# A change to a kernel

A Trainium2 kernel in raw Bass. Each change is traced through the code before it is run; then its result is given, and at the end why.

## The inputs

From the reference program:

~~~python
kernel_name = 'mk_gnn_ffn_d4_gnn_r16_c24d12'
~~~

The reference program's inputs, by name, type and shape:

~~~text
x: float32 [3125, 256]
src: int32 [53125]
dst: int32 [53125]
edge_attr_64: float32 [53125, 64]
edge_weight: float32 [53125]
L0_gnn_W: float32 [256, 256]
L0_gnn_b: float32 [256]
L0_gnn_a_src: float32 [1, 8, 32]
L0_gnn_a_trg: float32 [1, 8, 32]
L0_ffn_Wr: float32 [256, 8]
L0_ffn_br: float32 [8]
L0_ffn_W1: float32 [8, 256, 512]
L0_ffn_b1: float32 [8, 512]
L0_ffn_W2: float32 [8, 512, 256]
L0_ffn_b2: float32 [8, 256]
L0_ffn_gamma: float32 [256]
L0_ffn_beta: float32 [256]
L1_gnn_weight: float32 [256, 256]
L1_ffn_router_w1: float32 [256, 128]
L1_ffn_router_b1: float32 [128]
L1_ffn_router_w2: float32 [128, 6]
L1_ffn_router_b2: float32 [6]
L1_ffn_expert_w1: float32 [6, 256, 256]
L1_ffn_expert_b1: float32 [6, 256]
L1_ffn_expert_w2: float32 [6, 256, 256]
L1_ffn_expert_b2: float32 [6, 256]
L1_ffn_expert_w3: float32 [6, 256, 256]
L1_ffn_expert_b3: float32 [6, 256]
L2_gnn_W1: float32 [256, 256]
L2_gnn_b1: float32 [256]
L2_gnn_W2: float32 [256, 256]
L2_gnn_b2: float32 [256]
L2_gnn_W3: float32 [256, 256]
L2_gnn_b3: float32 [256]
L2_ffn_router_w: float32 [32, 256]
L2_ffn_router_b: float32 [32]
L2_ffn_W1: float32 [32, 256, 64]
L2_ffn_b1: float32 [32, 64]
L2_ffn_W2: float32 [32, 64, 256]
L2_ffn_b2: float32 [32, 256]
L3_gnn_W1: float32 [320, 256]
L3_gnn_b1: float32 [256]
L3_gnn_W2: float32 [256, 256]
L3_gnn_b2: float32 [256]
L3_gnn_Wg: float32 [320, 256]
L3_gnn_bg: float32 [256]
L3_gnn_gamma: float32 [256]
L3_gnn_beta: float32 [256]
L3_ffn_gamma: float32 [256]
L3_ffn_beta: float32 [256]
L3_ffn_Wr: float32 [256, 8]
L3_ffn_br: float32 [8]
L3_ffn_W1: float32 [8, 256, 512]
L3_ffn_b1: float32 [8, 512]
L3_ffn_W2: float32 [8, 512, 256]
L3_ffn_b2: float32 [8, 256]
~~~

## The kernel

This version passes the check below. Parts that the changes do not touch are left out, as marked.

~~~python
from contextlib import ExitStack
import concourse.bass as bass
from concourse import mybir
F32 = mybir.dt.float32
I32 = mybir.dt.int32
F32R = mybir.dt.float32r
ALU = mybir.AluOpType
ACT = mybir.ActivationFunctionType
X = mybir.AxisListType.X
RMAX = bass.bass_isa.ReduceOp.max
P = 128
NT = 25
# ... lines 13 to 18 left out
D = 256
KD = D // 128
RING = 5
# ... lines 22 to 44 left out
        self.sem = sem
        self.base = 0
    def at(self, n):
        return n + self.base
    def passed(self, n):
        self.base += n
class Signals:
    def __init__(self, sig):
        self.loaded = sig("loaded")
        self.chain = sig("chain")
        self.act_step = sig("act_step")
        self.pe_step = sig("pe_step")
        self.pool_step = sig("pool_step")
        self.gate_pool = sig("gate_pool")
        self.gate_act = sig("gate_act")
        self.gate_pe = sig("gate_pe")
        self.rows_ready = sig("rows_ready")
# ... lines 62 to 67 stand in the diff
        self.agg_ready = sig("agg_ready")
        self.added = sig("added")
        self.staged = sig("staged")
        self.tile_ready = sig("tile_ready")
        self.hid_ready = sig("hid_ready")
        self.hid_done = sig("hid_done")
        self.y_ready = sig("y_ready")
        self.y_done = sig("y_done")
        self.pre_ready = sig("pre_ready")
        self.relu_done = sig("relu_done")
        self.gpre_done = sig("gpre_done")
        self.gate_done = sig("gate_done")
        self.core_ready = sig("core_ready")
        self.msg_done = sig("msg_done")
# ... lines 82 to 99 left out
class Chain:
    def __init__(self, eng, steps):
        self.eng = eng
        self.steps = steps
        self.count = 0
    def mark(self, ins):
        self.count += 1
        ins.then_inc(self.steps.sem, 1)
    def wait(self):
        self.eng.wait_ge(self.steps.sem, self.steps.at(self.count))
# ... lines 110 to 116 left out
def rounds(eng, count, body):
    for i in range(count):
# ... lines 119 to 122 left out
def build_in(nc, io, out, ctx):
    def sb(name, shape, dt=F32, c=ctx):
        return c.enter_context(nc.sbuf_tensor(name, shape, dt))
    def sig(name):
        return Signal(ctx.enter_context(nc.semaphore(name)))
    TSMAX = max(2 * NT + 8, NT + 32) - 1
    xres = sb("xres", [P, NT, D])
# ... lines 130 to 141 left out
    small = sb("small", [P, 8, NT])
    ps = ctx.enter_context(nc.psum_tensor("ps", [128, 8, 512], F32))
# ... lines 144 to 197 left out
    def count_cells(dve):
# ... lines 199 to 208 left out
        nc.vector.tensor_tensor_scan(times_seen[:], again, ones[:, 0:1].to_broadcast([128, RUN]), 0.0, ALU.mult, ALU.add).then_inc(ch.sem, 1)
        nc.vector.tensor_tensor(found, found, trash, ALU.subtract).then_inc(ch.sem, 1)
# ... lines 211 to 228 left out
    def count_loops(dve, c0):
# ... lines 230 to 236 left out
        nc.vector.tensor_scalar(near, near, ROUND, float(CW + 1), ALU.subtract, ALU.mult).then_inc(ch.sem, 1)
# ... lines 238 to 246 left out
        def _(pool):
            count_edges(pool, many)
    def normalize(tag, src, gamma=None, beta=None, to_xn=False, to_featT=False, table=None, scale=None, add_to_x=False, count=0):
        with ExitStack() as c:
            gb = sb(tag + "_gb", [P, 2, D], F32, c) if gamma is not None else None
            mean2, diff, m2, var, sd, rstd, mean = (small[:, k, :] for k in range(7))
# ... lines 253 to 255 left out
            with nc.Block() as block:
# ... lines 257 to 259 left out
                def _(sp):
                    if gamma is not None:
                        sp.dma_start(gb[:, 0, :], gamma.partition_broadcast(P)).then_inc(g.loaded.sem, 16)
                        sp.dma_start(gb[:, 1, :], beta.partition_broadcast(P)).then_inc(g.loaded.sem, 16)
# ... lines 264 to 272 left out
                def _(dve):
# ... lines 274 to 280 left out
                    nc.vector.tensor_tensor(diff, stats[:, :, 1], stats[:, :, 4], ALU.subtract).then_inc(ch.sem, 1)
# ... lines 282 to 286 left out
                    nc.vector.scalar_tensor_tensor(var, var, D / 4.0, m2, ALU.mult, ALU.add).then_inc(g.pool_step.sem, 1)
                    dve.wait_ge(g.pool_step.sem, g.pool_step.at(1))
                    nc.vector.tensor_scalar(var, var, 1.0 / D, EPS, ALU.mult, ALU.add).then_inc(ch.sem, 1)
                    dve.wait_ge(g.act_step.sem, g.act_step.at(1))
                    nc.vector.reciprocal(rstd, sd).then_inc(g.pool_step.sem, 1)
                    dve.wait_ge(g.pool_step.sem, g.pool_step.at(2))
                    if scale is not None:
                        nc.vector.tensor_tensor(rstd, rstd, scale[:], ALU.mult).then_inc(g.pool_step.sem, 1)
                        dve.wait_ge(g.pool_step.sem, g.pool_step.at(3))
# ... lines 296 to 318 left out
                    def add_lot(i, first):
# ... lines 320 to 322 left out
                        for j in range(RING):
                            n = RING * i + j
                            nc.vector.tensor_scalar(stage[0:P, j, 0:D], src[:, bass.ds(n, 1), :].rearrange("p a d -> p (a d)"), mean[:, bass.ds(n, 1)],
                                                    rstd[:, bass.ds(n, 1)], ALU.subtract, ALU.mult).then_inc(ch.sem, 1)
                        lot = stage[0:P, :, 0:D]
                        for q, op in ((0, ALU.mult), (1, ALU.add)):
                            dve.wait_ge(ch.sem, ch.at(c0 + RING + q))
                            nc.vector.tensor_tensor(lot, lot, gb[:, q:q + 1, :].to_broadcast([P, RING, D]), op).then_inc(ch.sem, 1)
# ... lines 331 to 335 left out
                def _(act):
                    act.wait_ge(g.chain.sem, g.chain.at(PRE))
                    nc.scalar.activation(sd, var, ACT.Sqrt).then_inc(g.act_step.sem, 1)
                    def body(i, first):
                        for j in range(RING):
# ... lines 341 to 344 left out
                            if to_featT:
                                act.wait_ge(g.turned.sem, g.turned.at(n + 1))
                                nc.scalar.copy(featT[:, :, bass.ds(P * n, P)],
                                               ps[:, j, 0:KD * P].rearrange("p (k t) -> p k t", k=KD)).then_inc(g.evicted.sem, 1)
# ... lines 349 to 351 left out
                def _(pe):
                    def body(i, first):
                        for j in range(RING):
                            n = RING * i + j
                            pe.wait_ge(g.rows_ready.sem, g.rows_ready.at(n + 1))
                            if not first:
                                pe.wait_ge(g.evicted.sem, g.evicted.at(n - RING + 1))
# ... lines 359 to 375 left out
    NLOT = NT // RING
    def lot_of(i):
        return range(RING * i, RING * (i + 1))
    def moments(chain, i, src):
        lot = slice(RING * i, RING * (i + 1))
# ... lines 381 to 383 left out
        chain.wait()
        chain.mark(nc.vector.tensor_tensor(diff, stats[:, lot, 1], stats[:, lot, 4], ALU.subtract))
        chain.mark(nc.vector.tensor_tensor(m2, stats[:, lot, 2], stats[:, lot, 5], ALU.add))
        chain.wait()
        chain.mark(nc.vector.scalar_tensor_tensor(var, diff, D / 4.0, diff, ALU.mult, ALU.mult))
        chain.mark(nc.vector.scalar_tensor_tensor(mean, diff, -0.5, stats[:, lot, 1], ALU.mult, ALU.add))
        chain.wait()
        nc.vector.tensor_tensor(var, var, m2, ALU.add).then_inc(g.var_ready.sem, 1)
    def deviation(act, i, done, twice=False):
        lot = slice(RING * i, RING * (i + 1))
        grow, plus = ((1.0 + EPS) / D, eps2) if twice else (1.0 / D, eps1)
        act.wait_ge(g.var_ready.sem, g.var_ready.at(done + 1))
        nc.scalar.activation(small[:, 4, lot], small[:, 0, lot], ACT.Sqrt, bias=plus[:], scale=grow).then_inc(g.sd_ready.sem, 1)
    def scales(dve, chain, i, done, offset=True, by=None):
        lot = slice(RING * i, RING * (i + 1))
        mean, sd, rstd, nb = (small[:, k, lot] for k in range(3, 7))
        dve.wait_ge(g.sd_ready.sem, g.sd_ready.at(done + 1))
        chain.mark(nc.vector.reciprocal(rstd, sd))
        chain.wait()
        if by is not None:
            chain.mark(nc.vector.tensor_tensor(rstd, rstd, by[:, lot], ALU.mult))
            chain.wait()
        if offset:
            nc.vector.scalar_tensor_tensor(nb, mean, -1.0, rstd, ALU.mult, ALU.mult).then_inc(g.scaled.sem, 1)
    def row_of(act, t, src, lots_done):
        if t % RING == 0:
            act.wait_ge(g.scaled.sem, g.scaled.at(lots_done + 1))
        nc.scalar.activation(xn[:, t, :], src(t), ACT.Identity, bias=small[:, 6, t:t + 1], scale=small[:, 5, t:t + 1]).then_inc(g.xn_copied.sem, 1)
# ... lines 412 to 415 left out
    def turn_row(pe, t, bank):
        pe.wait_ge(g.xn_copied.sem, g.xn_copied.at(t + 1))
        if t >= 2:
            pe.wait_ge(g.evicted.sem, g.evicted.at(t - 1))
# ... lines 420 to 422 left out
    def turned_row(act, t, bank):
        act.wait_ge(g.turned.sem, g.turned.at(t + 1))
        nc.scalar.copy(featT[:, :, P * t:P * (t + 1)], ps[:, bank + t % 2, 0:KD * 128].rearrange("p (k t) -> p k t", k=KD)).then_inc(g.evicted.sem, 1)
# ... lines 426 to 518 left out
    def begin(hst, own, shift, top, zeros, sums):
# ... lines 520 to 526 left out
        mean2, diff, m2, var, sd, rstd, mean = (small[:, k, :] for k in range(7))
        with ExitStack() as c:
# ... lines 529 to 534 left out
            part = sb("part", [128, 2], F32, c)
# ... lines 536 to 545 left out
            count = [0]
# ... lines 547 to 576 left out
                    def mark(ins):
                        count[0] += 1
                        ins.then_inc(ch.sem, 1)
                        return count[0]
# ... lines 581 to 753 left out
    def att_pass(own, hst, shift, top, sums, zeros):
        LOTS = AL
        with ExitStack() as c:
            R = LOTS * ER
# ... lines 758 to 775 left out
                def _(pool):
                    gathers(pool, t_att, rows, R, g.msg_done)
# ... lines 778 to 956 left out
                def _(pool):
                    gathers(pool, table, rows, GR, g.agg_ready)
# ... lines 959 to 972 left out
                def _(act):
                    for l in range(NL):
                        if l >= KEPT:
                            act.wait_ge(slot_stored[l % KEPT].sem, slot_stored[l % KEPT].at(16 * (l // KEPT)))
                        act.wait_ge(g.pre_ready.sem, g.pre_ready.at(2 * l + 2))
                        nc.scalar.copy(kept[:, l % KEPT], ps[:, AB:AB + 2, :]).then_inc(g.hid_done.sem, 1)
# ... lines 979 to 1047 left out
                def _(pool):
                    nc.gpsimd.partition_all_reduce(top[:, 1, 0:1], top[:, 0, 0:1], EC, RMAX).then_inc(g.pool_step.sem, 1)
                @block.vector
                def _(dve):
                    nc.vector.tensor_tensor(flat(own), flat(own), flat(shift), ALU.subtract).then_inc(g.chain.sem, 1)
                @block.scalar
                def _(act):
                    act.wait_ge(g.chain.sem, g.chain.at(1))
                    nc.scalar.activation(flat(own), flat(own), ACT.Exp)
                    act.wait_ge(g.pool_step.sem, g.pool_step.at(1))
                    nc.scalar.activation(flat(shift), flat(shift), ACT.Exp, bias=top[0:P, 1, 0:1], scale=-1.0).then_inc(g.act_step.sem, 1)
                @block.vector
                def _(dve):
                    dve.wait_ge(g.act_step.sem, g.act_step.at(1))
                    nc.vector.scalar_tensor_tensor(flat(shift), flat(shift), 1e-10, flat(own), ALU.mult, ALU.add)
# ... lines 1063 to 1066 left out
                def _(dve):
                    nc.vector.tensor_scalar(deg[:, 1, :], deg[:, 0, :], 1.0, None, ALU.add).then_inc(g.chain.sem, 1)
                    dve.wait_ge(g.act_step.sem, g.act_step.at(1))
                    nc.vector.reciprocal(dinv[:], deg[:, 0, :]).then_inc(g.chain.sem, 1)
                @block.scalar
                def _(act):
                    act.wait_ge(g.chain.sem, g.chain.at(1))
                    nc.scalar.activation(deg[:, 0, :], deg[:, 1, :], ACT.Sqrt).then_inc(g.act_step.sem, 1)
            g.chain.passed(2), g.act_step.passed(1)
    def finish_sums(rw1, rb1, rw2, rb2, rh, L, E, many):
        RH = 128
        AB, ABANKS, ZB, HB, LB = 0, 3, 3, 5, 7
# ... lines 1079 to 1084 left out
                def _(pool):
                    count_edges(pool, many)
                @block.sync
                def _(sp):
                    sp.dma_start(w[:], halves(io["L1_gnn_weight"])).then_inc(g.loaded.sem, 16)
                    sp.dma_start(rw1[:], halves(io["L1_ffn_router_w1"])).then_inc(g.loaded.sem, 16)
                    sp.dma_start(rw2[:], io["L1_ffn_router_w2"]).then_inc(g.loaded.sem, 16)
                    sp.dma_start(rb2[:], io["L1_ffn_router_b2"].partition_broadcast(P)).then_inc(g.loaded.sem, 16)
                    with nc.allow_non_contiguous_dma(reason="128 numbers"):
                        sp.dma_start(rb1[:], io["L1_ffn_router_b1"].rearrange("(p a) -> p a", a=1)).then_inc(g.loaded.sem, 16)
                    store_rows(sp)
# ... lines 1096 to 1166 left out
    def convolutions():
        LAYERS = 3
        NQ = len(QUARTERS)
# ... lines 1170 to 1172 left out
        with ExitStack() as c:
# ... lines 1174 to 1185 left out
            def part(q, half):
# ... lines 1187 to 1207 left out
            with nc.Block() as block:
                @block.gpsimd
                def _(pool):
                    nc.gpsimd.iota(featT[:, 0, 0:N], [[1, N]], base=0, channel_multiplier=0, allow_small_or_imprecise_dtypes=True).then_inc(g.pool_step.sem, 1)
                    for l, q, s, n in all_halves():
                        pool.wait_ge(g.high_kept.sem, g.high_kept.at(n + 1))
                        nc.gpsimd.tensor_tensor(low[:, n % HR, :], source(l)[:, s, :], high[:, n % HR, :].bitcast(F32), ALU.subtract).then_inc(g.low_kept.sem, 1)
# ... lines 1215 to 1234 left out
                def _(pe):
# ... lines 1236 to 1274 left out
                    def weigh(l, q, i):
                        n = tile_number(l, q, i)
                        pe.wait_ge(g.loaded.sem, g.loaded.at(32 * (l + 1)))
                        pe.wait_ge(g.evicted.sem, g.evicted.at(4 * (NQ * l + q + 1)))
# ... lines 1279 to 1284 left out
                    for l in range(LAYERS):
                        for q in range(NQ):
                            before = (l, q - 1) if q > 0 else (l - 1, NQ - 1)
# ... lines 1288 to 1316 left out
                def _(dve):
                    def shared_low(l):
                        dve.wait_ge(g.shared_kept.sem, g.shared_kept.at(2 * l + 1))
                        nc.vector.tensor_tensor(shared[:, 1, :], ps[:, 4, 0:D], shared[:, 0, :].bitcast(F32), ALU.subtract).then_inc(g.shared_kept.sem, 1)
                    def keep(l, q):
                        c0 = QUARTERS[q][0] * P
                        dve.wait_ge(g.closed.sem, g.closed.at(NQ * l + q + 1))
                        for k in range(KD):
                            for half in range(2):
                                at = part(q, half)
                                nc.vector.tensor_copy(featT[:, k, c0 + at.start:c0 + at.stop], ps[:, bank(q, k, half), 0:at.stop - at.start]).then_inc(g.evicted.sem, 1)
                    dve.wait_ge(g.pool_step.sem, g.pool_step.at(1))
# ... lines 1329 to 1331 left out
                    for l in range(LAYERS):
                        shared_low(l)
                        for q, (t0, nt) in enumerate(QUARTERS):
                            keep(l, q)
                            for i in range(nt):
# ... lines 1337 to 1346 left out
                                else:
                                    nc.vector.tensor_tensor(xres[:, t, :], xres[:, t, :], h[:, n % 4, :], ALU.add).then_inc(g.chain.sem, 1)
        for n, sem in enumerate(wload):
# ... lines 1350 to 1365 left out
    def collect_and_project(place, gated):
        with ExitStack() as c:
# ... lines 1368 to 1371 left out
            ZB, HB, HBANKS = 0, 2, 6
            NL = 4
            with nc.Block() as block:
                @block.gpsimd
                def _(pool):
                    for t in range(NT):
                        nc.gpsimd.indirect_dma_start(out=y[:, t // RING, t % RING, :], out_offset=None, in_=t_slot,
                                                     in_offset=bass.IndirectOffsetOnAxis(ap=place[:, 0, t:t + 1], axis=0)).then_inc(gath[t // RING].sem, 16)
                @block.sync
                def _(sp):
# ... lines 1382 to 1390 left out
                    for j in range(RING):
                        sp.wait_ge(store[j].sem, store[j].at(16 * NLOT))
                @block.tensor
                def _(pe):
                    def project(t):
                        pe.wait_ge(g.evicted.sem, g.evicted.at(t + 1))
# ... lines 1397 to 1408 left out
                def _(dve):
# ... lines 1410 to 1415 left out
                    for i in range(NLOT):
                        dve.wait_ge(gath[i].sem, gath[i].at(16 * RING))
                        for j, t in enumerate(lot_of(i)):
                            nc.vector.scalar_tensor_tensor(xres[:, t, :], y[:, i % YR, j, :], 0.0, xres[:, t, :], ALU.max, ALU.add).then_inc(g.used.sem, 1)
# ... lines 1420 to 1426 left out
                        scales(dve, chain, i, i)
                    for t in range(RING * (NLOT - 2), NT):
                        biased(t)
                    marked.append(chain.count)
                @block.scalar
                def _(act):
                    for i in range(NLOT):
                        deviation(act, i, i)
                        for t in lot_of(i):
                            row_of(act, t, lambda t: xres[:, t, :], i)
                            if t >= 1:
                                turned_row(act, t - 1, ZB)
                    turned_row(act, NT - 1, ZB)
        g.chain.passed(marked.pop()), g.loaded.passed(16 * NL), g.used.passed(NT), g.hid_done.passed(NT), g.hid_ready.passed(NT)
        g.xn_copied.passed(NT), g.turned.passed(NT), g.evicted.passed(NT), g.var_ready.passed(NLOT), g.sd_ready.passed(NLOT), g.scaled.passed(NLOT)
        for s in store:
            s.passed(16 * NLOT)
        for i in range(NLOT):
            gath[i].passed(16 * RING)
    def edge_gated(gated, gb, gcol, bcol, wr, br):
        w1g, w2, b2, eaT = gated
        GE = 2 * ER
        with ExitStack() as c:
# ... lines 1450 to 1472 left out
            with nc.Block() as block:
                @block.gpsimd
                def _(pool):
                    def offset(n):
# ... lines 1477 to 1481 left out
                        nc.gpsimd.tensor_tensor(xres[:, t, :], xres[:, t, :], gb[:, 1, :], ALU.add)
                    for n in range(NCH):
# ... lines 1484 to 1495 left out
                        offset(n)
                @block.sync
                def _(sp):
# ... lines 1499 to 1502 left out
                    sp.dma_start(gb[:, 1, :], io["L3_gnn_beta"].partition_broadcast(P)).then_inc(g.experts_in.sem, 16)
                    sp.dma_start(gb[:, 0, :], io["L3_gnn_gamma"].partition_broadcast(P)).then_inc(g.experts_in.sem, 16)
# ... lines 1505 to 1509 left out
                    for l in range(ER, NL):
                        sp.wait_ge(g.pre_ready.sem, g.pre_ready.at(2 * (l - ER) + 2))
                        attributes_in(sp, eaT, l, 1)
                        sp.wait_ge(g.msg_done.sem, g.msg_done.at(2 * (ER * (l - ER) + 1) + 2))
                        early_products_in(l)
                @block.tensor
                def _(pe):
# ... lines 1517 to 1523 left out
                    def turn_pre(n, i, j, first):
# ... lines 1525 to 1527 left out
                        mm.then_inc(g.tile_ready.sem, 1)
# ... lines 1529 to 1533 left out
                    def agg(n, i, j, first):
                        pe.wait_ge(g.msg_done.sem, g.msg_done.at(2 * n + 2))
# ... lines 1536 to 1542 left out
                def _(act):
                    def relu(n, i, j, first):
                        act.wait_ge(g.tile_ready.sem, g.tile_ready.at(n + 1))
# ... lines 1546 to 1562 left out
                def _(dve):
# ... lines 1564 to 1566 left out
                    def gpre(n, i, j, first):
# ... lines 1568 to 1571 left out
                        if not first:
                            dve.wait_ge(g.msg_done.sem, g.msg_done.at(2 * (n - GE + 1)))
# ... lines 1574 to 1576 left out
                    def biased(n, i, j, first):
# ... lines 1578 to 1580 left out
                        nc.vector.tensor_tensor(msg[:, j, :], ps[:, j, 0:D], b2[:], ALU.add).then_inc(g.msg_done.sem, 1)
                    def gated(n, i, j, first):
                        s = j
                        dve.wait_ge(g.msg_done.sem, g.msg_done.at(2 * n + 1))
                        dve.wait_ge(g.gate_done.sem, g.gate_done.at(n + 1))
                        nc.vector.tensor_tensor(msg[:, s, :], msg[:, s, :], pre_of(n)[:, D:2 * D], ALU.mult).then_inc(g.msg_done.sem, 1)
# ... lines 1587 to 1590 left out
                        dve.wait_ge(g.agg_ready.sem, g.agg_ready.at(n + 1))
                        dve.wait_ge(g.added.sem, g.added.at(n + 1))
                        f = featT[:, :, bass.ds(b, EC)]
                        nc.vector.tensor_tensor(f, f, ps[:, j, 0:KD * EC].rearrange("p (k t) -> p k t", k=KD), ALU.add).then_inc(g.added.sem, 1)
                    steps(dve, NCH, GE, [(1, biased), (4, gpre), (1, gated), (0, add)])
        for j in range(2 * GE):
            gath[j].passed(16 * (NCH // 2 // GE))
        attributes_passed()
        for j in range(ER):
            early_in[j].passed(16 * ((NL - j + ER - 1) // ER))
        gated_w_in.passed(16 * GATED_WEIGHTS), g.experts_in.passed(16 * NF), g.added.passed(1 + NCH), g.msg_done.passed(2 * NCH)
        for s in (g.tile_ready, g.relu_done, g.gate_done, g.core_ready, g.agg_ready):
            s.passed(NCH)
        g.pre_ready.passed(NCH // 2), g.gpre_done.passed(NCH // 2)
# ... lines 1605 to 1612 stand in the diff
                    store_rows(sp)
                @block.tensor
                def _(pe):
                    def sums_back(t):
                        if t >= RING:
                            pe.wait_ge(g.msg_done.sem, g.msg_done.at(t - RING + 1))
                        for k in range(KD):
                            mm = nc.tensor.transpose(ps[:, t % RING, k * 128:(k + 1) * 128], featT[:, k, P * t:P * (t + 1)], ident[:])
                        mm.then_inc(g.tile_ready.sem, 1)
                    def logits(t):
                        pe.wait_ge(g.evicted.sem, g.evicted.at(t + 1))
# ... lines 1624 to 1656 stand in the diff
                @block.scalar
                def _(act):
                    def turned_rows(t):
                        act.wait_ge(g.turned.sem, g.turned.at(t + 1))
# ... lines 1661 to 1680 stand in the diff
        marks = []
        t3 = lambda k: work[:, k * T * E:(k + 1) * T * E].rearrange("p (t e) -> p t e", e=E)
        v2 = lambda k: work[:, 6 * T * E + (k - 6) * T:6 * T * E + (k - 5) * T]
        bc = lambda ap: ap.unsqueeze(2).to_broadcast([P, T, E])
        ie = iota[:, 0:E].unsqueeze(1).to_broadcast([P, T, E])
        with nc.Block() as block:
            count = [0]
            if many:
                meanwhile(block, many)
            @block.vector
            def _(dve):
                def link(ins):
                    count[0] += 1
                    ins.then_inc(ch.sem, 1)
                    dve.wait_ge(ch.sem, ch.at(count[0]))
                def exp_of(ap):
                    marks.append((count[0], ap))
                    dve.wait_ge(g.act_step.sem, g.act_step.at(len(marks)))
                def softmax(a):
                    link(nc.vector.tensor_reduce(v2(6), a, X, ALU.max))
                    link(nc.vector.tensor_tensor(a, a, bc(v2(6)), ALU.subtract))
# ... lines 1702 to 1719 left out
                for k in range(picks):
# ... lines 1721 to 1730 left out
                    if k + 1 < picks:
                        link(nc.vector.tensor_scalar(t3(1), t3(2 + k), -3e38, None, ALU.mult))
                        link(nc.vector.tensor_tensor(t3(4), t3(2 + k), a, ALU.mult))
                        link(nc.vector.tensor_tensor(a, a, t3(4), ALU.subtract))
                        link(nc.vector.tensor_tensor(a, a, t3(1), ALU.add))
                if picks == 2:
                    link(nc.vector.tensor_tensor(v2(9), v2(9), v2(8), ALU.subtract))
# ... lines 1738 to 1744 left out
            def _(act):
                for at, ap in marks:
                    act.wait_ge(ch.sem, ch.at(at))
                    nc.scalar.activation(ap, ap, ACT.Exp).then_inc(g.act_step.sem, 1)
        ch.passed(count[0]), g.act_step.passed(len(marks))
    def norm_route(w, bias, L, E):
# ... lines 1751 to 1753 left out
        with nc.Block() as block:
            @block.sync
            def _(sp):
                sp.dma_start(w, halves(io["L2_ffn_router_w"])).then_inc(g.loaded.sem, 16)
                sp.dma_start(bias, io["L2_ffn_router_b"].partition_broadcast(P)).then_inc(g.loaded.sem, 16)
                store_rows(sp)
            @block.tensor
            def _(pe):
                def unread(columns):
                    nc.tensor.matmul(ps[:, UB, 0:columns], ident[:], xres[:, 0:2, :].rearrange("p t d -> p (t d)")[:, 0:columns], start=True, stop=True)
# ... lines 1764 to 1766 left out
                def logits(t):
                    pe.wait_ge(g.evicted.sem, g.evicted.at(t + 1))
# ... lines 1769 to 1779 left out
            def _(dve):
                chain = Chain(dve, g.chain)
                moments(chain, 0, lambda t: xres[:, t, :])
                for i in range(NLOT):
                    if i + 1 < NLOT:
                        moments(chain, i + 1, lambda t: xres[:, t, :])
                    scales(dve, chain, i, i, offset=False)
                    for t in lot_of(i):
                        nc.vector.tensor_scalar(xn[:, t, :], xres[:, t, :], small[:, 3, t:t + 1], small[:, 5, t:t + 1], ALU.subtract, ALU.mult).then_inc(g.xn_copied.sem, 1)
                dve.wait_ge(g.y_ready.sem, g.y_ready.at(1))
                for b in range(banks):
                    ts = slice(b * per_bank, min(NT, (b + 1) * per_bank))
                    n = ts.stop - ts.start
                    nc.vector.tensor_tensor(L[:, ts, :], ps[0:P, LB + b, 0:n * E].rearrange("p (t e) -> p t e", e=E),
                                            bias.unsqueeze(1).to_broadcast([P, n, E]), ALU.add)
                marked.append(chain.count)
            @block.scalar
            def _(act):
                deviation(act, 0, 0)
                for i in range(NLOT):
                    if i + 1 < NLOT:
                        deviation(act, i + 1, i + 1)
                    for t in lot_of(i):
                        turned_row(act, t, ZB)
        g.chain.passed(marked.pop()), g.loaded.passed(32), g.y_ready.passed(1)
        g.xn_copied.passed(NT), g.turned.passed(NT), g.evicted.passed(NT), g.var_ready.passed(NLOT), g.sd_ready.passed(NLOT)
    def two_experts(w1, b1, w2, bias, acc):
# ... lines 1807 to 1809 left out
        with ExitStack() as c:
            hid = sb("f0_hid", [128, E, F, BT * P], F32, c)
            gb = sb("f0_gb", [P, 2, D], F32, c)
# ... lines 1813 to 1818 left out
            def var_number(b, second):
                return made.index((b, second)) + 1
            rooted = [p for b in range(LAST + 1) for p in ([(b - 2, 1)] if b >= 2 else []) + ([(b - 1, 0)] if b >= 1 else [])]
            rooted += [(LAST - 1, 1), (LAST, 0), (LAST, 1)]
            def sd_number(b, second):
                return rooted.index((b, second)) + 1
            with nc.Block() as block:
                meanwhile(block, TWO_COUNTS)
                @block.sync
                def _(sp):
                    sp.dma_start(gb[:, 0, :], io["L0_ffn_gamma"].partition_broadcast(P)).then_inc(g.loaded.sem, 16)
                    sp.dma_start(gb[:, 1, :], io["L0_ffn_beta"].partition_broadcast(P)).then_inc(g.loaded.sem, 16)
                    store_rows(sp)
                    for j in range(RING):
                        sp.wait_ge(store[j].sem, store[j].at(16 * NLOT))
# ... lines 1834 to 1860 left out
                def _(act):
                    def spread(number):
                        b, second = number // 2, number % 2
                        act.wait_ge(g.var_ready.sem, g.var_ready.at(var_number(b, second)))
                        nc.scalar.activation(small[:, 4, lot(b)], small[:, 0, lot(b)], ACT.Sqrt, bias=eps1[:], scale=1.0 / D).then_inc(g.sd_ready.sem, 1)
                    def rows(b):
                        act.wait_ge(g.scaled.sem, g.scaled.at(b + 1))
                        for t in tiles_of(b):
                            nc.scalar.activation(xn[:, t, :], xres[:, t, :], ACT.Identity, bias=small[:, 6, t:t + 1], scale=small[:, 5, t:t + 1]).then_inc(g.xn_copied.sem, 1)
# ... lines 1870 to 1888 left out
                def _(dve):
                    chain = Chain(dve, g.chain)
                    dve.wait_ge(g.loaded.sem, g.loaded.at(32))
                    def moments_of(b, src):
# ... lines 1893 to 1895 left out
                        chain.wait()
                        chain.mark(nc.vector.tensor_tensor(diff, stats[:, lot(b), 1], stats[:, lot(b), 4], ALU.subtract))
                        chain.mark(nc.vector.tensor_tensor(m2, stats[:, lot(b), 2], stats[:, lot(b), 5], ALU.add))
                        chain.wait()
                        chain.mark(nc.vector.scalar_tensor_tensor(var, diff, D / 4.0, diff, ALU.mult, ALU.mult))
                        chain.mark(nc.vector.scalar_tensor_tensor(mean, diff, -0.5, stats[:, lot(b), 1], ALU.mult, ALU.add))
                        chain.wait()
                        nc.vector.tensor_tensor(var, var, m2, ALU.add).then_inc(g.var_ready.sem, 1)
                    def reciprocals(b, second):
                        dve.wait_ge(g.sd_ready.sem, g.sd_ready.at(sd_number(b, second)))
                        chain.mark(nc.vector.reciprocal(small[:, 5, lot(b)], small[:, 4, lot(b)]))
                        chain.wait()
                    def prepared(b):
# ... lines 1909 to 1911 left out
                        chain.wait()
# ... lines 1913 to 1918 left out
                    def residual(b):
# ... lines 1920 to 1922 left out
                        chain.wait()
                        for j, t in enumerate(tiles_of(b)):
                            chain.mark(nc.vector.scalar_tensor_tensor(xres[:, t, :], scaled[:, j, :], small[:, 5, t:t + 1], xres[:, t, :], ALU.mult, ALU.add))
                        chain.wait()
                        moments_of(b, xres)
                    def offsets(b):
                        reciprocals(b, 1)
                        nc.vector.scalar_tensor_tensor(small[:, 6, lot(b)], small[:, 3, lot(b)], -1.0, small[:, 5, lot(b)], ALU.mult, ALU.mult).then_inc(g.scaled.sem, 1)
# ... lines 1931 to 1948 left out
    def dispatch(tag, E, picks, work, take_row, put_row, expert, leads, TS, loads, many=0, place=None, wake=0):
# ... lines 1950 to 1952 left out
        with ExitStack() as c:
# ... lines 1954 to 1959 left out
            before = running.rearrange("p e t -> p t e")
# ... lines 1961 to 1980 left out
            count = [0]
            with nc.Block() as block:
                @block.sync
                def _(sp):
                    with nc.allow_non_contiguous_dma(reason="bias columns"):
                        for d, s in loads:
                            sp.dma_start(d, s).then_inc(g.experts_in.sem, 16)
                    for s in store:
                        sp.wait_ge(s.sem, s.at(16 * NLOT))
                @block.gpsimd
                def _(pool):
                    nc.gpsimd.memset(whole(CUTS), 1.0).then_inc(g.cut_marks.sem, 1)
                    pool.wait_ge(g.cut_marks.sem, g.cut_marks.at(1))
                    nc.gpsimd.memset(cmp[:, :, 0:1], 0.0).then_inc(g.cut_marks.sem, 1)
                    count_edges(pool, many)
                @block.scalar
                def _(act):
                    for q, lot in enumerate(lots):
                        act.wait_ge(g.tile_found.sem, g.tile_found.at(q + 1))
                        for m in lot:
                            nc.scalar.activation(by_tile_hot[:, m, :], by_tile_hot[:, m, :].bitcast(F32), ACT.Identity, scale=flat(ids)[:, m:m + 1]).then_inc(g.numbered.sem, 1)
# ... lines 2002 to 2019 left out
                def _(dve):
                    def link(ins):
                        count[0] += 1
                        ins.then_inc(g.chain.sem, 1)
                        dve.wait_ge(g.chain.sem, g.chain.at(count[0]))
# ... lines 2025 to 2084 left out
    def expert_tiles(E, TS, take_row, put_row, expert, leads, LD, hidden, last, every=0, affine=None, wake=0):
        stays = put_row is None
        NH = len(hidden)
        R = 4
# ... lines 2089 to 2093 left out
        cut = Carver(featT[:].rearrange("p k n -> p (k n)"))
# ... lines 2095 to 2109 left out
        TB = lambda j: j % 2
        HB = lambda l, j: 2 + 2 * l + j % 2
# ... lines 2112 to 2114 left out
        with nc.Block() as block:
# ... lines 2116 to 2139 left out
            def _(sp):
                def weights_in(l):
                    expert_of = tile_experts(sp, nc.sync, l)
                    def f(n, i, j, first):
                        e = expert_of(n, j)
                        if not (first and j < R):
                            sp.wait_ge(product[l].sem, product[l].at(n - R + 1))
                        sp.dma_start(w[l][:, j % R], hidden[l][1][bass.ds(e, 1)].rearrange("e (k p) f -> p (e k) f", p=128)).then_inc(wload[R * l + j % R].sem, 16)
                    return f
                steps(sp, TS, RI, [(leads[l], weights_in(l)) for l in range(NH)])
# ... lines 2150 to 2191 left out
            def _(act):
# ... lines 2193 to 2197 left out
                def rectify(l):
                    wide, column, func = hidden[l][0], hidden[l][2], hidden[l][3]
                    expert_of = tile_experts(act, nc.scalar, l)
                    def f(n, i, j, first):
# ... lines 2202 to 2205 left out
                        for q in range(0, wide, 128):
                            m = min(128, wide - q)
                            done = nc.scalar.activation(inT[l + 1][0:m, j % R, q // 128, :], ps[0:m, HB(l, j), q:q + P], func, bias=column(e, q // 128)[0:m])
# ... lines 2209 to 2218 left out
            def _(dve):
                dve.wait_ge(g.experts_in.sem, g.experts_in.at(16 * LD))
                def scale_in(n, i, j, first):
# ... lines 2222 to 2224 left out
                    for k in range(KD):
                        done = nc.vector.tensor_scalar(inT[0][:, j % R, k, :], ps[:, TB(j), k * P:(k + 1) * P], affine[0][:, k:k + 1], affine[1][:, k:k + 1], ALU.mult, ALU.add)
                    done.then_inc(g.evicted.sem, 1)
                def rectify(l):
                    wide, column = hidden[l][0], hidden[l][2]
                    expert_of = tile_experts(dve, nc.vector, l)
                    def f(n, i, j, first):
# ... lines 2232 to 2235 left out
                        for q in range(0, wide, 128):
                            m = min(128, wide - q)
                            done = nc.vector.tensor_scalar(inT[l + 1][0:m, j % R, q // 128, :], ps[0:m, HB(l, j), q:q + P], column(e, q // 128)[0:m], 0.0, ALU.add, ALU.max)
# ... lines 2239 to 2279 left out
            def _(sp):
                load_back(sp, y, 2)
                for i in range(NLOT):
                    sp.wait_ge(g.used.sem, g.used.at(2 * RING * (i + 1)))
                    sp.dma_start(result[i * RING * P:(i + 1) * RING * P, :].rearrange("(t p) d -> p t d", p=P), xres[:, RING * i:RING * (i + 1), :]).then_inc(g.loaded.sem, 16)
                sp.wait_ge(g.loaded.sem, g.loaded.at(16 * NLOT))
            @block.vector
            def _(dve):
                for i in range(NLOT):
                    add_back(dve, i, y, pw)
# ... lines 2290 to 2295 left out
                def _(pool):
                    count_edges(pool, RUN)
                @block.sync
                def _(sp):
                    load_back(sp, y, 2)
                @block.vector
                def _(dve):
                    chain = Chain(dve, g.chain)
                    for i in range(NLOT):
                        add_back(dve, i, y, pw)
                        dve.wait_ge(g.used.sem, g.used.at(2 * RING * (i + 1)))
                        moments(chain, i, lambda t: xres[:, t, :])
                        scales(dve, chain, i, i, by=dinv)
                    marked.append(chain.count)
                @block.scalar
                def _(act):
                    for i in range(NLOT):
                        deviation(act, i, i)
                        for t in lot_of(i):
                            row_of(act, t, lambda t: xres[:, t, :], i)
# ... lines 2316 to 2337 left out
                def _(sp):
                    sp.dma_start(wr[:], halves(io["L0_ffn_Wr"])).then_inc(g.loaded.sem, 16)
                    sp.dma_start(br[:], io["L0_ffn_br"].partition_broadcast(P)).then_inc(g.loaded.sem, 16)
                @block.vector
                def _(dve):
                    nc.vector.tensor_reduce(mean[:, :, P:P + 1], featT[:, :, 0:REAL], X, ALU.add).then_inc(g.chain.sem, 1)
                    wait_chain(dve, 1)
                    nc.vector.tensor_scalar(mean[:, :, P:P + 1], mean[:, :, P:P + 1], 1.0 / REAL, None, ALU.mult).then_inc(g.chain.sem, 1)
                    wait_chain(dve, 2)
                    nc.vector.tensor_copy(mean[:, :, 0:P], mean[:, :, P:P + 1].to_broadcast([128, KD, P])).then_inc(g.chain.sem, 1)
                    dve.wait_ge(g.turned.sem, g.turned.at(1))
                    nc.vector.tensor_tensor(L[:, 0, :], ps[0:P, 0, 0:E], br[:], ALU.add).then_inc(g.chain.sem, 1)
                @block.tensor
                def _(pe):
                    pe.wait_ge(g.loaded.sem, g.loaded.at(32))
                    pe.wait_ge(g.chain.sem, g.chain.at(3))
                    for k in range(KD):
                        mm = nc.tensor.matmul(ps[0:P, 0, 0:E], mean[:, k, 0:P], wr[:, k, :], start=(k == 0), stop=(k == KD - 1))
                    mm.then_inc(g.turned.sem, 1)
# ... lines 2357 to 2361 left out
                def _(sp):
                    for j in range(2):
                        r = nc.sync.value_load(pick[0:1, j:j + 1], min_val=0, max_val=E - 1)
                        sp.dma_start(w1[:, j], io["L0_ffn_W1"][bass.ds(r, 1)].rearrange("e (k p) f -> p (e k) f", p=128)).then_inc(wload[j].sem, 16)
                        sp.dma_start(w2[:, j], io["L0_ffn_W2"][bass.ds(r, 1)].rearrange("e (k p) f -> p (e k) f", p=128)).then_inc(wload[j].sem, 16)
                        sp.dma_start(b1rows[:, j, :], io["L0_ffn_b1"][bass.ds(r, 1)].rearrange("e (f p) -> (e f) p", p=128)).then_inc(wload[j].sem, 16)
                        sp.dma_start(b2[:, j, :], io["L0_ffn_b2"][bass.ds(r, 1)].rearrange("e d -> (e d)").partition_broadcast(P)).then_inc(wload[j].sem, 16)
                @block.tensor
                def _(pe):
                    for j in range(2):
                        pe.wait_ge(wload[j].sem, wload[j].at(64))
                        mm = nc.tensor.transpose(ps[:, 0, 4 * j:4 * j + 4], b1rows[:, j, :], ident[0:4, 0:4])
                    mm.then_inc(g.turned.sem, 1)
                @block.vector
                def _(dve):
                    dve.wait_ge(g.turned.sem, g.turned.at(1))
                    nc.vector.tensor_copy(b1[:].rearrange("p e f -> p (e f)"), ps[:, 0, 0:8])
                    nc.vector.tensor_scalar(bias[:], b2[:, 0, :], pw[:, 0, :], None, ALU.mult).then_inc(g.chain.sem, 1)
                    wait_chain(dve, 1)
                    nc.vector.scalar_tensor_tensor(bias[:], b2[:, 1, :], pw[:, 1, :], bias[:], ALU.mult, ALU.add)
                    for j in range(2):
                        nc.vector.tensor_scalar(w2[:, j], w2[:, j], pw[:, j, :], None, ALU.mult)
# ... lines 2384 to 2448 left out
    def ffn3(gated):
        E, H = 8, 512
        TS = 2 * NT + E - 1
        with ExitStack() as c:
# ... lines 2453 to 2456 left out
            gb = sb("f3_gb", [P, 2, D], F32, c)
# ... lines 2458 to 2542 left out
~~~

## The check

Each version is built for the chip and then run in the instruction-level simulator with its race detector on. The run must end, and the outputs must be finite and agree with the reference within bounds. A version can fail by a data race, a semaphore race, a deadlock, NaN or inf, wrong values, a read of memory that it has not written, or a refusal by the build. The simulator fills memory that was never written with NaN and refuses most reads of bytes that still belong to an earlier tile.

## Change 1, to the kernel above

~~~diff
--- before.py
+++ after.py
@@ -62,6 +62,7 @@
         self.turned = sig("turned")
         self.evicted = sig("evicted")
         self.xn_copied = sig("xn_copied")
+        self.updated = sig("updated")
         self.stored = sig("stored")
         self.used = sig("used")
         self.one_hot = sig("one_hot")
@@ -1605,8 +1606,16 @@
         g.act_step.passed(NCH // ER), g.one_hot.passed(NCH // ER)
     def finish_gated(gb, gcol, bcol, wr, br, L, E):
         with ExitStack() as c:
-            part = sb("fg_part", [P, RING, D], F32, c)
+            part = sb("fg_part", [P, 2, RING, D], F32, c)
             ZB, LB = 5, 7
+            FIRST, SECOND = 0, 1
+            order = [(0, FIRST)]
+            for i in range(1, NLOT):
+                order += [(i, FIRST), (i - 1, SECOND)]
+            order.append((NLOT - 1, SECOND))
+            first_scaled = []
+            def before(i, which):
+                return order.index((i, which))
             with nc.Block() as block:
                 @block.sync
                 def _(sp):
@@ -1624,33 +1633,35 @@
                         for k in range(KD):
                             mm = nc.tensor.matmul(ps[:, LB, E * t:E * (t + 1)], featT[:, k, P * t:P * (t + 1)], wr[:, k, :], start=(k == 0), stop=(k == KD - 1))
                         return mm
-                    for t in range(2 * RING):
+                    for t in range(3 * RING):
                         sums_back(t)
                     for t in range(NT):
                         turn_row(pe, t, ZB)
-                        if t + 2 * RING < NT:
-                            sums_back(t + 2 * RING)
+                        if t + 3 * RING < NT:
+                            sums_back(t + 3 * RING)
                         if t >= 1:
                             logits(t - 1)
                     logits(NT - 1).then_inc(g.y_ready.sem, 1)
                 @block.vector
                 def _(dve):
                     chain = Chain(dve, g.chain)
+                    def second_moments(i):
+                        dve.wait_ge(g.updated.sem, g.updated.at(i + 1))
+                        moments(chain, i, lambda t: xres[:, t, :])
                     for i in range(NLOT):
-                        lot = lot_of(i)
                         dve.wait_ge(g.tile_ready.sem, g.tile_ready.at(RING * (i + 1)))
                         moments(chain, i, lambda t: ps[:, t % RING, 0:D])
-                        if i > 0:
-                            scales(dve, chain, i - 1, 2 * i - 1)
-                        for j, t in enumerate(lot):
-                            nc.vector.scalar_tensor_tensor(part[:, j, :], ps[:, j, 0:D], small[:, 3, t:t + 1], gb[:, 0, :], ALU.subtract, ALU.mult).then_inc(g.msg_done.sem, 1)
-                        scales(dve, chain, i, 2 * i, offset=False)
-                        dve.wait_ge(g.msg_done.sem, g.msg_done.at(RING * (i + 1)))
-                        for j, t in enumerate(lot):
-                            chain.mark(nc.vector.scalar_tensor_tensor(xres[:, t, :], part[:, j, :], small[:, 5, t:t + 1], xres[:, t, :], ALU.mult, ALU.add))
-                        chain.wait()
-                        moments(chain, i, lambda t: xres[:, t, :])
-                    scales(dve, chain, NLOT - 1, 2 * NLOT - 1)
+                        if i >= 2:
+                            scales(dve, chain, i - 2, before(i - 2, SECOND))
+                        for j, t in enumerate(lot_of(i)):
+                            nc.vector.scalar_tensor_tensor(part[:, i % 2, j, :], ps[:, j, 0:D], small[:, 3, t:t + 1], gb[:, 0, :], ALU.subtract, ALU.mult).then_inc(g.msg_done.sem, 1)
+                        scales(dve, chain, i, before(i, FIRST), offset=False)
+                        first_scaled.append(chain.count)
+                        if i >= 1:
+                            second_moments(i - 1)
+                    scales(dve, chain, NLOT - 2, before(NLOT - 2, SECOND))
+                    second_moments(NLOT - 1)
+                    scales(dve, chain, NLOT - 1, before(NLOT - 1, SECOND))
                     dve.wait_ge(g.y_ready.sem, g.y_ready.at(1))
                     nc.vector.tensor_tensor(L, ps[:, LB, 0:NT * E].rearrange("p (t e) -> p t e", e=E), br.unsqueeze(1).to_broadcast([P, NT, E]), ALU.add)
                     marked.append(chain.count)
@@ -1661,20 +1672,28 @@
                         for k in range(KD):
                             last = nc.scalar.activation(featT[:, k, P * t:P * (t + 1)], ps[:, ZB + t % 2, k * 128:(k + 1) * 128], ACT.Identity, bias=bcol[:, k:k + 1], scale=gcol[:, k:k + 1])
                         last.then_inc(g.evicted.sem, 1)
-                    deviation(act, 0, 0)
-                    deviation(act, 0, 1, twice=True)
+                    done = 0
                     for i in range(NLOT):
-                        if i + 1 < NLOT:
-                            deviation(act, i + 1, 2 * i + 2)
+                        while done <= before(min(i + 2, NLOT - 1), FIRST) or done <= before(i, SECOND):
+                            deviation(act, order[done][0], done, twice=order[done][1] == SECOND)
+                            done += 1
                         for t in lot_of(i):
                             row_of(act, t, lambda t: xres[:, t, :], i)
                             if t >= 1:
                                 turned_rows(t - 1)
-                        if i + 1 < NLOT:
-                            deviation(act, i + 1, 2 * i + 3, twice=True)
                     turned_rows(NT - 1)
+                @block.gpsimd
+                def _(pool):
+                    for i in range(NLOT):
+                        pool.wait_ge(g.chain.sem, g.chain.at(first_scaled[i]))
+                        pool.wait_ge(g.msg_done.sem, g.msg_done.at(RING * (i + 1)))
+                        lot, x = part[:, i % 2], xres[:, RING * i:RING * (i + 1), :]
+                        rstd = small[:, 5, RING * i:RING * (i + 1)].unsqueeze(2).to_broadcast([P, RING, D])
+                        nc.gpsimd.tensor_tensor(lot, lot, rstd, ALU.mult).then_inc(g.pool_step.sem, 1)
+                        pool.wait_ge(g.pool_step.sem, g.pool_step.at(i + 1))
+                        nc.gpsimd.tensor_tensor(x, x, lot, ALU.add).then_inc(g.updated.sem, 1)
         g.chain.passed(marked.pop())
-        g.msg_done.passed(NT), g.tile_ready.passed(NT), g.evicted.passed(NT)
+        g.msg_done.passed(NT), g.tile_ready.passed(NT), g.evicted.passed(NT), g.updated.passed(NLOT), g.pool_step.passed(NLOT)
         g.xn_copied.passed(NT), g.turned.passed(NT), g.y_ready.passed(1), g.var_ready.passed(2 * NLOT), g.sd_ready.passed(2 * NLOT), g.scaled.passed(NLOT)
     def choose(L, T, E, softmaxes, picks, work, load_scale=None, index_out=None, pw=None, many=0):
         ch = g.chain
~~~

### Trace

1. Hunks in order.
 - Signals gains `updated`, one more semaphore.
 - `fg_part` goes from [P, RING, D] to [P, 2, RING, D], 5120 to 10240 bytes per partition. `order`, `before` and `first_scaled` are Python bookkeeping.
 - PE primes 3·RING `sums_back` calls instead of 2·RING (banks 0-4, `tile_ready`, `msg_done`).
 - DVE delays second moments by one lot and the second `scales` by two. Its xres update and two waits (`msg_done`, `chain.wait`) go.
 - ACT issues deviations from `order`.
 - New Pool block: part *= rstd, then xres += part, using `chain`, `msg_done`, `pool_step`, `updated`.
 - The `passed` line adds `updated` NLOT and `pool_step` NLOT.

2. Numbering. NLOT = 5. `order` = 0F,1F,0S,2F,1S,3F,2S,4F,3S,4S, at indices 0 to 9. The DVE emits `var_ready` as: trip 0: 0F; trip 1: 1F,0S; trip 2: 2F,1S; trip 3: 3F,2S; trip 4: 4F,3S; tail: 4S. The sequences are identical. ACT runs `order` with `done` = index, so `deviation` waits for `done + 1` and reads the right lot. `scales` waits for `before + 1`, for example `scales(0)` second at `sd_ready` 3. `eps2` goes only with S. Totals are 10, 10 and `scaled` 5, as passed.

3. Can PE and DVE block each other at the start? `sums_back(14)` waits `msg_done` 10, given by the parts of trips 0 and 1. Trip 1 needs `tile_ready` 10, `sd_ready` 2 and `updated` 1 (Pool, after chain and `msg_done` 5). None needs PE past tile 9. Trip 2 needs `tile_ready` 15, which the priming gives before PE stops at `turn_row(0)`. With only 10 primed it would stop; the 3·RING closes it.

4. ACT, i = 0: the loop condition runs indices 0-3. Index 3 (2F) needs `var_ready` 4, from DVE trip 2's first moments, reachable by step 3. Trip 2 then takes `scales(0)` S with `sd_ready` 3, giving `scaled` 1, and rows 0-4 proceed.

5. ACT, i = 1: indices 4 and 5. Index 5 (3F) needs `tile_ready` 20, that is `sums_back(19)`, issued at PE t = 4 after `turn_row(4)`: `xn_copied` 5, `evicted` 3. ACT has finished row 4 and `turned_rows(3)`, so `evicted` reaches 4. `logits(2)` at t = 3 waits `evicted` 3, also met. `sums_back(19)` waits `msg_done` 15, from trip 2. No cycle.

6. ACT, i = 2: indices 6 and 7. Index 7 needs `tile_ready` 25: PE t = 9, `xn_copied` 10, `evicted` 8, `logits(7)` at t = 8 with `evicted` 8; ACT has done `turned_rows(8)`, 9 evictions. `msg_done` 20 comes in trip 3, whose second `scales(1)` needs `sd_ready` 5, issued at i = 1. At i = 3, index 8 (3S) comes from trip 4, which needs `sd_ready` 7 and 8, both issued. At i = 4, index 9 (4S) follows `scales(3)` on `sd_ready` 9 and `updated` 5. The tail ends.

7. Pool inputs. `pool.wait_ge(g.chain.sem, g.chain.at(first_scaled[i]))`: is the reciprocal the last mark counted? With `offset=False` and no `by`, yes, and `chain.wait()` brackets it, so no later increment can stand in. The last part write is covered by `msg_done` 5(i+1). The DVE is a strict FIFO and these increments come from it alone. `first_scaled` is filled by the vector body before the gpsimd body; `choose` relies on the same definition order for `marks`, in a vector body followed by a scalar one.

8. Pool to Pool. The add reads what the multiply wrote. The Trainium skill, in its GPSIMD Engine Reference, says consecutive Pool instructions are no barrier between cores; here `pool_step` i+1 is waited for in between, and each core stays on its own partitions too. Operands are all SBUF: lot and x are [P, 5, 256], rstd is [P, 5] widened by a zero step. No PSUM operand.

9. Is the half of `part` reused too early? Trip 2 writes half 0 again. Pool's add of lot 0 read it, and DVE waited for `updated` 1 in `second_moments(0)` of trip 1. Trip 4 rewrites it after `updated` 3, waited for in trip 3. Covered each time.

10. The removed waits. The removed `msg_done` wait guarded part's read and mean's rewrite. `second_moments(i)` rewrites `small[:, 3]` of lot i, which the part instructions read. Pool waited for their `msg_done`, then raised `updated`, which DVE awaits. The chain wait after the xres write is replaced by `updated`, raised by the add itself, before the xres moments.

11. Other columns of `small`. rstd row 5, lot i: Pool's multiply reads it; DVE rewrites it in trip i+2, after `updated` i+1. var row 0: ACT reads F, and `sd_ready` is awaited before S rewrites it. m2 is read by the last add of moments, whose completion raises `var_ready`; that deviation's `sd_ready` covers it. sd row 4: ACT's S write waits on an S `var_ready` issued after the reciprocal's `chain.wait()`. Lots use disjoint columns. The `stats` writes are in left-out lines 381-383; the printed reads are chain-marked and waited for.

12. ACT's `row_of` reads xres: Pool add, `updated`, DVE, `scaled`, ACT. Ordered. `turned_rows(t)` overwrites featT columns of tile t after `turned` t+1; `sums_back(t)` was issued earlier on PE, whose matmuls complete in order by the TensorE page. Running further ahead only widens this gap.

13. PSUM. Tile t+5 writes bank t%5 only after `msg_done` t+1, and that part read follows the lot's moments reads. Banks 5/6 keep the evicted waits, bank 7 is read after `y_ready`. No bank is shared anew.

14. Values: part·rstd + xres, same operation order. Counters: `updated` 5, `pool_step` 5, matching five of each increment.

15. Space and semaphores: growth is 5120 bytes; the total cannot be formed because the surrounding allocations are left out. `edge_gated`'s buffers live in its own `ExitStack`, closed before this function. One more semaphore counts against the 256 on the core, of which some are reserved; the total is unseen too.

16. Weighing. No printed line gives a race, cycle or wrong count. The riskiest new access is Pool's in-place use of `part` and rstd beside DVE's next lots, closed by `dve.wait_ge(g.updated.sem, g.updated.at(i + 1))`. The residual risk is the unseen SBUF total. The forecast is that it will pass.

Verdict before the run: it passes the check (chance of passing: 90 in 100).

### Result

The version passed the check. It also gave the right result on a Trainium2 chip.

## Why change 1 passed

A near version deadlocked:

~~~text
DeadlockException: Deadlock detected!
simulate(): machine quiescent with 53 timeline(s) still parked — deadlock:
  core 0 I-59138: parked on SemWait { wait: SyncWait { sync_type: semaphore, id: 111, ant_name: Some("xn_copied"), wait_mode: sem_ge_imm, wait_value: Some(201), wait_reg: None }, receive_overhead_ns: 0 }
  core 0 I-59215: parked on SemWait { wait: SyncWait { sync_type: semaphore, id: 111, ant_name: Some("xn_copied"), wait_mode: sem_ge_imm, wait_value: Some(201), wait_reg: None }, receive_overhead_ns: 29 }
[cut]
~~~

From that version to this one:

~~~diff
--- before.py
+++ after.py
@@ -1634,10 +1634,10 @@
                             mm = nc.tensor.matmul(ps[:, LB, E * t:E * (t + 1)], featT[:, k, P * t:P * (t + 1)], wr[:, k, :], start=(k == 0), stop=(k == KD - 1))
                         return mm
-                    for t in range(2 * RING):
+                    for t in range(3 * RING):
                         sums_back(t)
                     for t in range(NT):
                         turn_row(pe, t, ZB)
-                        if t + 2 * RING < NT:
-                            sums_back(t + 2 * RING)
+                        if t + 3 * RING < NT:
+                            sums_back(t + 3 * RING)
                         if t >= 1:
                             logits(t - 1)
~~~

The change could most easily have broken in the number of tiles PE transposes before its first `turn_row`. `turn_row(0)` waits for `xn_copied` 1, which needs ACT's row 0. ACT at i = 0 first issues order indices 0 to 3, and index 3 (lot 2, first) needs `var_ready` 4. It then needs `scaled` 1. Both now come from DVE trip 2, which opens by waiting for `tile_ready` 15.

`for t in range(3 * RING):` supplies those 15 tiles before PE can stop. The later `sums_back(t + 3 * RING)` keeps the same lead.

The near version has `2 * RING`. PE gives 10 tiles, then waits for a row that depends on tile 14, while tile 14 stands behind that wait on PE's queue: a cycle. Its message shows waits on `xn_copied` for 201. That fits `g.xn_copied.at(1)` over a base of 200, so it is likely `turn_row(0)`; the message does not name the lines. The two versions differ only in these PE lines.

The deciding rule, that a wait must not stand ahead of the work it depends on in one engine's queue, follows from the code, and the message agrees with it.

The trace in hindsight. Step 3 decided it: "With only 10 primed it would stop". The near run bears that out. Its wait counts, and those of steps 4 to 6, recount correctly.

Step 1, "the second `scales` by two": it moved from trip i+1 to trip i+2, one trip later. Step 11, "DVE rewrites it in trip i+2": this holds for lots 0 to 2. Lots 3 and 4 are rewritten after the loop, following `updated` 4 and 5, so the order still stands.

The pass settles the space and semaphore doubts of step 15. Step 11's account of the `stats` writes rested on left-out lines.

To carry over. When a software pipeline on one engine is made a lot deeper, recount how many items its feeding engine issues before that engine's first wait on the pipeline's result.
